# A change to a kernel

A Trainium2 kernel in raw Bass. Each change is traced through the code before it is run; then its result is given, and at the end why.

## The inputs

From the reference program:

~~~python
kernel_name = 'mk_gnn_ffn_d1_gnn_r8_cb85c2'
~~~

The reference program's inputs, by name, type and shape:

~~~text
x: float32 [384, 1024]
src: int32 [6144]
dst: int32 [6144]
edge_type_5: int32 [6144]
L0_gnn_edge_type_weights: float32 [4]
L0_gnn_wq: float32 [1024, 1024]
L0_gnn_bq: float32 [1024]
L0_gnn_wk: float32 [1024, 1024]
L0_gnn_bk: float32 [1024]
L0_gnn_wv: float32 [1024, 1024]
L0_gnn_bv: float32 [1024]
L0_gnn_wiq: float32 [1024, 1024]
L0_gnn_biq: float32 [1024]
L0_gnn_wik: float32 [1024, 1024]
L0_gnn_bik: float32 [1024]
L0_gnn_wiv: float32 [1024, 1024]
L0_gnn_biv: float32 [1024]
L0_gnn_wo: float32 [1024, 1024]
L0_gnn_bo: float32 [1024]
L0_ffn_q_w: float32 [1024, 1024]
L0_ffn_k_w: float32 [1024, 1024]
L0_ffn_v_w: float32 [64, 1024, 128]
L0_ffn_o_w: float32 [64, 128, 1024]
L0_ffn_sel_v_w: float32 [64, 1024]
L0_ffn_sel_o_w: float32 [64, 1024]
L0_ffn_route_scale: float32 [1]
~~~

## The kernel

This version passes the check below. Parts that the changes do not touch are left out, as marked.

~~~python
import concourse.bass as bass
from concourse import mybir
from contextlib import ExitStack
P = 128
N = 384
NT = N // P
D = 1024
KT = D // P
HALF = D // 2
EDGES = 6144
CHUNKS = EDGES // P
GD = 64
PAIRS = D // P
FH = 8
FE = 8
GROUPS = 2 * FH
EPS = 1e-5
GNN_SCALE = 1.0 / 8.0
FFN_SCALE = float(P) ** -0.5
NO_EDGE = -(2.0 ** 120)
RING = 3
U_PAIR = 3 * PAIRS
U_WO = U_PAIR + 3 * PAIRS
U_ROUTER = U_WO + 8
U_HEAD = U_ROUTER + 1
SLOTS = 8
SLOT_TILES = SLOTS * P
LANE = 32
DIRECT = SLOTS
COPIES = 15
COPY_BUFS = 10
EXPERTS = 24
def ring_order():
    for h in range(FH):
        yield "q", h
        yield "k", h
        for i in range(8):
            yield "v", h, i
    for i in range(8):
        yield "d", i
# ... lines 41 to 54 left out
PLACE = {name: U_HEAD + n for n, name in enumerate(laid_out())}
UNITS = U_HEAD + len(PLACE)
R = {name: U_HEAD + n for n, name in enumerate(ring_order())}
assert U_ROUTER % RING == 2
LN_BANKS = (6, 7, 3, 4, 5, 0)
WO_BANKS = ((3, 4, 5), (0, 1, 2))
LN_STEPS = 2 * NT
RF = 2
VF = ((2, 3, 4), (0, 1, 2))
SF = TF = (5, 6, 7)
YF = ((3, 4), (5, 6))
OF_LAST = ((7, 5, 6), (0, 3, 4))
STAGES = SLOTS
SOLO = 3
PIECE = CHUNKS // PAIRS
REPEATED = 2.0 ** 20
def q_bank(h):
    return 3 if h == 1 else 1
def k_bank(h):
    return 1 if h == 1 else 7
def context_bank(h):
    return 2 if h else 0
def turned_bank(h):
    return 0 if h else 1
def act_rows(n):
    return n // SLOTS * (SLOTS + SOLO) + n % SLOTS + min(n % SLOTS, SOLO)
def dve_rows(n):
    return n // SLOTS * (SLOTS - SOLO) + max(n % SLOTS - SOLO, 0)
def landed(h):
    return 16 * h
def dve_copies(h, r):
    return 8 * h + r + 1
def act_copies(h, r):
    return 7 * h + min(r + 1, 7)
class Tally:
    def __init__(self, sem):
        self.sem, self.n, self.turns = sem, 0, 0
    def add(self, instruction):
        instruction.then_inc(self.sem, 1)
        self.n += 1
    def value(self):
        return self.turns + self.n
    def enter(self, turn, per_turn):
        self.start, self.per_turn = self.n, per_turn
        self.turns = turn * per_turn
    def leave(self, turns):
        assert self.n - self.start == self.per_turn, (self.n - self.start, self.per_turn)
        self.n, self.turns = self.start + self.per_turn * turns, 0
def gnn_switch_kernel(nc, x_in, units, biases, bo, edge_type_weights, route_scale, edge_cols, src_row, dst_row, out):
    fp32, f32r, bf16 = mybir.dt.float32, mybir.dt.float32r, mybir.dt.bfloat16
    fp16, int32 = mybir.dt.float16, mybir.dt.int32
    ALU, ACT, AX = mybir.AluOpType, mybir.ActivationFunctionType, mybir.AxisListType.X
    ctx = ExitStack()
    with ctx:
        def sb(name, shape, dt):
            return ctx.enter_context(nc.sbuf_tensor(name, shape, dt))
        def sem(name):
            return ctx.enter_context(nc.semaphore(name))
# ... lines 113 to 140 left out
        normed = scratch[:, 3072:6144].rearrange("p (t d) -> p t d", t=NT)
        rows = scratch[:, 0:2 * PIECE * P].bitcast(int32).rearrange("p (a n) -> p a n", a=2)
        keys = scratch[:, 1536:1536 + PIECE * P]
        same = scratch[:, 3072:3072 + PIECE * (PIECE + 1) * P // 4].bitcast(bf16)
        later = scratch[:, 2304:2304 + PIECE * P]
        picked = scratch[:, 5424:5424 + 4 * CHUNKS].rearrange("p (k c) -> p k c", k=4)
        S = scratch[:, 0:6 * N].rearrange("p (t n) -> p t n", t=6)
# ... lines 148 to 151 left out
        F = scratch[:, 3072:3072 + NT * N].rearrange("p (t n) -> p t n", t=NT)
# ... lines 153 to 157 left out
        slots = scratch[:, 0:SLOTS * P].rearrange("p (a d) -> p a d", a=SLOTS)
# ... lines 159 to 162 left out
        ident = sb("ident", [P, P], fp32)
# ... lines 164 to 196 left out
        row = sb("row", [P, 1], fp32)
# ... lines 198 to 202 left out
        bank = [ctx.enter_context(nc.psum_tensor(f"bank{i}", [P, 512], fp32)) for i in range(8)]
        slots_dram = nc.dram_tensor("slots_scratch", (SLOT_TILES, P), fp32).ap()
        sums_dram = nc.dram_tensor("sums_scratch", (2 * N, D), fp32).ap()
        mask_dram = nc.dram_tensor("mask_scratch", (N * N, 1), fp32).ap()
# ... lines 207 to 210 left out
        x0_landed = sem("x0_landed")
        x_landed = [sem(f"x_landed{t}") for t in range(NT)]
# ... lines 213 to 215 left out
        normed_T, hT_hi_done, hT_lo_done = sem("normed_T"), sem("hT_hi_done"), sem("hT_lo_done")
# ... lines 217 to 228 left out
        scores_done, max_ready, exp_done, norm_done = (sem("scores_done"), sem("max_ready"), sem("exp_done"),
                                                       sem("norm_done"))
        probs_T, pT_done = sem("probs_T"), sem("pT_done")
# ... lines 232 to 240 left out
        slots_T, gcT_act, gcT_dve = sem("slots_T"), sem("gcT_act"), sem("gcT_dve")
# ... lines 242 to 249 left out
        f_probs_T, f_pT_hi, f_pT_lo = sem("f_probs_T"), sem("f_pT_hi"), sem("f_pT_lo")
# ... lines 251 to 255 left out
        def out_part(table, n):
            return table[:, n // 2 * 2:n // 2 * 2 + 2, n % 2 * HALF:(n % 2 + 1) * HALF]
        def stage(i):
            if i < 3:
                return y_rows[(3, 1, 2)[i]]
            return x[:, i - 3, :] if i < 6 else y_more[:, i - 6, :]
        def turned(chunk):
            return bank[(7, 6)[chunk]][:]
# ... lines 264 to 268 left out
        def _(sp):
            def load_x(t):
                sp.dma_start(x[:, t, :], x_tiles[:, t, :]).then_inc(x_landed[t], 16)
            def load_first(s):
                sp.dma_start(w_raw[:, s, :], units[s]).then_inc(raw_landed[s], 16)
            for f in range(2):
                cols = slice(f * HALF, (f + 1) * HALF)
                sp.dma_start(x[:, 0, cols], x_tiles[:, 0, cols]).then_inc((x0_landed, x_landed[0])[f], 16)
            load_x(1)
            load_x(2)
            load_first(0)
            load_first(1)
            sp.dma_start(rows[:, 0, :], src_row[0].partition_broadcast(P)).then_inc(rows_landed, 16)
            sp.dma_start(rows[:, 1, :], dst_row[0].partition_broadcast(P)).then_inc(rows_landed, 16)
            load_first(2)
            sp.dma_start(bo_row, bo.partition_broadcast(P)).then_inc(bo_landed, 16)
# ... lines 285 to 305 left out
            def load_unit(*name):
                r = R[name]
                sp.wait_ge(lo_ready[r % RING], r // RING)
                sp.dma_start(w_raw[:, r % RING, :], units[PLACE[name]]).then_inc(raw_landed[r % RING], 16)
            def load_out(h, n):
                if n == 0 and h:
                    sp.wait_ge(y_done, SLOTS * h)
                sp.dma_start(out_part(o_raw, n),
                             units[PLACE["o", h, n]].rearrange("p (k n) -> p k n", k=2)).then_inc(o_landed, 16)
            def load_slots(h):
                sp.wait_ge(gated_rows_landed, 16 * 6 * (h + 1))
                if h:
                    sp.wait_ge(slots_T, 2 * h)
                sp.dma_start(slots, slots_dram.rearrange("(a p) d -> p a d", p=P)).then_inc(slots_landed, 16)
            load_unit("q", 0)
            load_unit("k", 0)
# ... lines 322 to 343 left out
            def load_sums(n):
                if n == 0:
                    for b in range(STAGES):
                        sp.wait_ge(y_landed[b], landed(FH - 1))
                dst = x[:, n, :] if n < NT else y_rows[n - NT]
                sp.dma_start(dst, sums_dram[n * P:(n + 1) * P, :]).then_inc(sums_landed[n % NT], 16)
            for i in range(3, 7):
                load_unit("d", i)
# ... lines 352 to 363 left out
        def _(pool):
            pool.memset(minus_half[:], -0.5).then_inc(pool_consts, 1)
            pool.memset(ident[:], 0.0).then_inc(pool_step, 1)
            pool.wait_ge(pool_step, 1)
            pool.affine_select(out=ident[:], in_=ident[:], compare_op=ALU.not_equal, fill=1.0, base=0,
                               pattern=[[-1, P]], channel_multiplier=1).then_inc(pool_consts, 1)
            def rstds_of(turn, first, end):
                for t in range(first, end):
                    n = turn * NT + t + 1
                    pool.wait_ge(var_ready, n)
                    pool.tensor_tensor(rstd[:, t:t + 1], var_eps[:, t:t + 1], minus_half[:],
                                       ALU.pow).then_inc(pool_step, 1)
                    pool.wait_ge(pool_step, 3 + turn + n)
                    pool.tensor_tensor(shift[:, t:t + 1], neg_mean[:, t:t + 1], rstd[:, t:t + 1],
                                       ALU.mult).then_inc(rstd_ready, 1)
            def make_lo(u, s):
                pool.wait_ge(hi_ready, u + 1)
                pool.tensor_tensor(w_lo[:, s, :], w_raw[:, s, :], w_hi[:, s, :].bitcast(fp32),
                                   ALU.subtract).then_inc(lo_ready[s], 1)
            def scatter(cells, values, landed):
                pool.indirect_dma_start(out=mask_dram, out_offset=bass.IndirectOffsetOnAxis(ap=cells, axis=0),
                                        in_=values, in_offset=None, bounds_check=N * N - 1,
                                        oob_is_err=False).then_inc(landed, 16)
            pool.memset(later, 1.0).then_inc(pool_step, 1)
            pool.memset(no_edge, NO_EDGE).then_inc(pool_step, 1)
# ... lines 389 to 428 left out
            def lo_of(*name):
                r = R[name]
                s = r % RING
                pool.wait_ge(hi_ready, r + 1)
                pool.tensor_tensor(w_lo[:, s, :], w_raw[:, s, :], w_hi[:, s, :].bitcast(fp32),
                                   ALU.subtract).then_inc(lo_ready[s], 1)
            def scatter_rows(h, k, t):
                if k == 0 and t == 0:
                    pool.wait_ge(gated_rows_ready, 6 * (h + 1))
                    if h == 0:
                        pool.wait_ge(slots_known, 2)
                        pool.wait_ge(zeros_landed, 32)
                    else:
                        pool.wait_ge(slots_landed, 16 * h)
                c = (k * NT + t) * FH + h
                pool.indirect_dma_start(out=slots_dram, out_offset=bass.IndirectOffsetOnAxis(ap=slot_of[:, c:c + 1], axis=0),
                                        in_=gated_rows[:, k, t, :], in_offset=None, bounds_check=SLOT_TILES - 1,
                                        oob_is_err=False).then_inc(gated_rows_landed, 16)
            def add_rows(h, i):
                n = h * SLOTS + i
# ... lines 449 to 458 left out
                pool.indirect_dma_start(out=sums_dram, out_offset=bass.IndirectOffsetOnAxis(ap=row_of[:, h, i:i + 1], axis=0),
                                        in_=stage(i), in_offset=None, bounds_check=2 * N - 1,
                                        oob_is_err=False, compute_op=ALU.add).then_inc(y_landed[i], 16)
            lo_of("q", 0)
            lo_of("k", 0)
# ... lines 464 to 483 left out
                    lo_of("k", h + 1)
                else:
                    lo_of("d", 0)
                    lo_of("d", 1)
                for i in range(SLOTS):
                    add_rows(h - 1, i)
            for i in range(3, 8):
                lo_of("d", i)
        @block.scalar
        def _(act):
            act.wait_ge(pool_consts, 1)
            act.activation(warm[:], minus_half[:], ACT.Exp).then_inc(act_warm, 1)
            act.dma_start(edge[:], edge_cols).then_inc(edge_landed, 16)
            for dst, src in ((etw[:], edge_type_weights.partition_broadcast(P)), (bias[:], biases),
                             (rs[:], route_scale.partition_broadcast(P))):
                act.dma_start(dst, src).then_inc(consts_landed, 16)
            def hi_at(base, step, per):
                first, turn = base
                u = first + step
                s = u % RING
                landed = 16 * (u // RING + 1)
                act.wait_ge(raw_landed[s], turn * (16 * per // RING) + landed)
                act.wait_ge(unit_used, turn * per + (u - (RING - 1)))
                act.activation(w_hi[:, s, :], w_raw[:, s, :], ACT.Copy).then_inc(hi_ready, 1)
            def hi_fixed(u, fresh=False):
                s = u % RING
                act.wait_ge(raw_landed[s], 16 * (u // RING + 1))
                if not fresh:
                    act.wait_ge(unit_used, u - (RING - 1))
                act.activation(w_hi[:, s, :], w_raw[:, s, :], ACT.Copy).then_inc(hi_ready, 1)
            def normalise(turn, t):
                act.wait_ge(rstd_ready, turn * NT + t + 1)
                act.activation(normed[:, t, :], x[:, t, :], ACT.Identity, scale=rstd[:, t:t + 1],
                               bias=shift[:, t:t + 1]).then_inc(normed_ready, 1)
            def hT_his(turn, t):
                for f in range(2):
                    n = 2 * t + f
                    act.wait_ge(normed_T, turn * LN_STEPS + n + 1)
                    act.activation(hT_hi[:, 4 * f:4 * f + 4, t * P:(t + 1) * P],
                                   bank[LN_BANKS[n]][:].rearrange("p (k n) -> p k n", k=4),
                                   ACT.Copy).then_inc(hT_hi_done, 1)
            def load_rows(piece_words):
                act.dma_start(rows[:, 0, :], src_row[piece_words].partition_broadcast(P)).then_inc(rows_landed, 16)
                act.dma_start(rows[:, 1, :], dst_row[piece_words].partition_broadcast(P)).then_inc(rows_landed, 16)
            normalise(0, 0)
            normalise(0, 1)
# ... lines 530 to 551 left out
            def q2_hi_of(turn, b):
                act.wait_ge(unit_used, U_PAIR + 1 + turn * 3)
                act.activation(q2_hi[:], bank[6][:, 0:N], ACT.Identity, bias=b).then_inc(q2_hi_done, 1)
            def k2_hi_of(turn, b, at=6):
                act.wait_ge(unit_used, U_PAIR + 2 + turn * 3)
                act.activation(k2_hi[:], bank[at][:, 0:N], ACT.Identity, bias=b).then_inc(k2_hi_done, 1)
            def v2_of(pair):
                act.wait_ge(v2_back, pair + 1)
                act.activation(v2, bank[7][:, 0:N].rearrange("p (t d) -> p t d", t=NT), ACT.Copy).then_inc(v2_done, 1)
            def pT_of(pair, head, group=None):
                banks = NT * (head if group is None else group)
                for m in range(NT):
                    act.wait_ge(probs_T, pair * 6 + NT * head + m + 1)
                    act.activation(pT[:, head, m, :], bank[banks + m][:, 0:N], ACT.Copy).then_inc(pT_done, 1)
            def exp_of(pair, head):
                act.wait_ge(max_ready, pair * 2 + head + 1)
                for t in range(NT):
                    c = NT * head + t
                    act.activation(S[:, c, :], S[:, c, :], ACT.Exp, bias=neg_mx[:, c:c + 1],
                                   accum_out=row_sum[:, c:c + 1]).then_inc(exp_done, 1)
            def oT_hi_of(pair, at):
                act.wait_ge(pair_out, pair + 1)
                act.activation(oT_hi[:, at, :], bank[7][:, 0:N], ACT.Copy).then_inc(oT_hi_done, 1)
            q2_hi_of(0, bias[:, 3, 0:1])
# ... lines 576 to 614 left out
            act.activation(route[:, 0].rearrange("p g e -> p (g e)"), bank[RF][:, 0:N], ACT.Exp,
                           scale=-1.0).then_inc(router_exp, 1)
            def f_hi_of(dst, b, done, need):
                act.wait_ge(unit_used, need)
                act.activation(dst[:], bank[b][:, 0:N], ACT.Copy).then_inc(done, 1)
            def f_exp_of(head):
                if head > 1:
                    act.wait_ge(y_landed[0], landed(head - 1))
                for t in range(NT):
                    act.wait_ge(f_max, head * NT + t + 1)
                    act.activation(F[:, t, :], bank[SF[t]][:, 0:N], ACT.Exp, bias=neg_mx[:, t:t + 1],
                                   scale=FFN_SCALE, accum_out=row_sum[:, t:t + 1]).then_inc(f_exp, 1)
            def fv_hi_of(head):
                act.wait_ge(v_gated, head * 6 + 6)
                act.activation(v2_hi[:], v_sum, ACT.Copy).then_inc(fv_hi_done, 1)
            def f_pT_hi_of(head, banks=TF):
                for m in range(NT):
                    act.wait_ge(f_probs_T, head * NT + m + 1)
                    act.activation(pT_hi[:, m, :], bank[banks[m]][:, 0:N], ACT.Copy).then_inc(f_pT_hi, 1)
            def context_of(head):
                act.wait_ge(f_context, head + 1)
                act.activation(context, bank[context_bank(head)][:, 0:N], ACT.Copy).then_inc(context_ready, 1)
            def hi_ring(*name):
                r = R[name]
                s = r % RING
                act.wait_ge(raw_landed[s], 16 * (r // RING + 1))
                act.wait_ge(unit_used, r - (RING - 1))
                act.activation(w_hi[:, s, :], w_raw[:, s, :], ACT.Copy).then_inc(hi_ready, 1)
            copy_register = [act.alloc_register(f"act_copy{n}") for n in range(COPIES // 2)]
            copy_value = [None] * (COPIES // 2)
            def copy_experts(h):
                act.wait_ge(experts_known, 3)
                act.load(copy_register, over_at[0:1, h, 16:16 + COPIES // 2])
                for n in range(COPIES // 2):
                    copy_value[n] = act.snap(copy_register[n], min_val=0, max_val=(FE - 1) * D, guaranteed_mod_val=0,
                                             out_of_modulus=D)
            def copy_out(h, m):
                if m == 1:
                    act.wait_ge(o_landed, 16 * 8 * (h + 1))
                    if h:
                        act.wait_ge(y_done, SLOTS * h)
                if m >= COPY_BUFS:
                    act.wait_ge(y_done, SLOTS * h + (m - COPY_BUFS) // 2 + 1)
                act.activation(copied[:, m % COPY_BUFS, :], late[:, bass.ds(copy_value[m // 2], D)],
                               ACT.Copy).then_inc(copied_act, 1)
            def q_hi(h):
                f_hi_of(q2_hi, q_bank(h), fq_hi_done, R["q", h] + 1)
            def k_hi(h):
                f_hi_of(k2_hi, k_bank(h), fk_hi_done, R["k", h] + 1)
            def gcT_of(h):
                act.wait_ge(slots_T, 2 * h + 1)
                act.activation(gcT[:, 0, :], turned(0), ACT.Copy).then_inc(gcT_act, 1)
            def y_out(h, i, f):
                n = h * SLOTS + i
                act.wait_ge(y_done, n + 1)
                if f == 0:
                    if h:
                        act.wait_ge(y_landed[i], landed(h))
                    elif i == 3:
                        act.wait_ge(x_stored, 16)
                act.activation(stage(i)[:, f * HALF:(f + 1) * HALF], bank[YF[i % 2][f]][:],
                               ACT.Copy).then_inc(y_act, 1)
            def gc_hi_of(e):
                act.wait_ge(gated_T, e + 1)
                act.activation(hT_hi[:, e, :], bank[1 + e % 2][:, 0:N], ACT.Copy).then_inc(gc_hi_done, 1)
# ... lines 680 to 737 left out
        def _(dve):
            step = Tally(dve_step)
            def settled():
                dve.wait_ge(step.sem, step.value())
            def layer_stats(t, f):
                step.add(dve.bn_stats(stats[:, t, f, :], x[:, t, f * HALF:(f + 1) * HALF]))
            def layer_moments(t):
                settled()
                step.add(dve.bn_aggr(moments[:, t, :], stats[:, t].rearrange("p f s -> p (f s)")))
                settled()
                step.add(dve.tensor_scalar(neg_mean[:, t:t + 1], moments[:, t, 0:1], -1.0, None, ALU.mult))
                dve.tensor_scalar(var_eps[:, t:t + 1], moments[:, t, 1:2], EPS, None, ALU.add).then_inc(var_ready, 1)
            def hT_los(turn, t):
                for f in range(2):
                    n = 2 * t + f
                    dve.wait_ge(hT_hi_done, turn * LN_STEPS + n + 1)
                    to = (slice(None), slice(4 * f, 4 * f + 4), slice(t * P, (t + 1) * P))
                    dve.tensor_tensor(hT_lo[to], bank[LN_BANKS[n]][:].rearrange("p (k n) -> p k n", k=4),
                                      hT_hi[to].bitcast(fp32), ALU.subtract).then_inc(hT_lo_done, 1)
            dve.wait_ge(x0_landed, 16)
            layer_stats(0, 0)
            dve.wait_ge(x_landed[0], 16)
            layer_stats(0, 1)
            layer_moments(0)
            dve.wait_ge(edge_landed, 16)
            step.add(dve.tensor_copy(key[:], edge[:, 1, :]))
            step.add(dve.tensor_scalar(code[:], edge[:, 2, :], 3.0, None, ALU.add))
            settled()
            step.add(dve.scalar_tensor_tensor(key[:], edge[:, 0, :], float(N), key[:], ALU.mult, ALU.add))
            step.add(dve.tensor_scalar(code[:], code[:], 3, None, ALU.bitwise_and))
            settled()
            step.add(dve.tensor_copy(kind[:], code[:]))
            for t in range(1, NT):
                dve.wait_ge(x_landed[t], 16)
                layer_stats(t, 0)
                layer_stats(t, 1)
                layer_moments(t)
            dve.wait_ge(consts_landed, 16 * 3)
            dve.scalar_tensor_tensor(etw_abs[:], etw[:], -1.0, etw[:], ALU.mult, ALU.max).then_inc(etw_abs_ready, 1)
            dve.wait_ge(rstd_ready, NT)
            dve.tensor_scalar(normed[:, NT - 1, :], x[:, NT - 1, :], moments[:, NT - 1, 0:1], rstd[:, NT - 1:NT],
                              ALU.subtract, ALU.mult).then_inc(last_normed, 1)
            for t in range(NT):
                hT_los(0, t)
            def make_lo(turn, s):
                dve.wait_ge(hi_ready, turn * RING + (s + 1))
                dve.tensor_tensor(w_lo[:, s, :], w_raw[:, s, :], w_hi[:, s, :].bitcast(fp32),
                                  ALU.subtract).then_inc(lo_ready[s], 1)
            make_lo(0, 1)
            dve.wait_ge(etw_exp, 1)
            dve.tensor_scalar(w8[:], w8[:], 1.0, None, ALU.add).then_inc(etw_exp1, 1)
            def qkv_lo_of(j, i, dst, hi):
                dve.wait_ge(qkv_hi_done, j * 3 + i + 1)
                dve.scalar_tensor_tensor(dst[:, j, :], bank[i][:, 0:N], bias[:, i, bass.ds(j, 1)],
                                         hi[:, j, :].bitcast(fp32), ALU.add, ALU.subtract).then_inc(qkv_lo_done, 1)
            def key_row(j):
                dve.wait_ge(rows_landed, j * 32 + 32)
                dve.scalar_tensor_tensor(keys, rows[:, 0, :], float(N), rows[:, 1, :], ALU.mult,
                                         ALU.add).then_inc(keys_made, 1)
            def repeats(j, first, end):
                dve.wait_ge(keys_made, j + 1)
                for c in range(first, end):
                    at, wide = j * PIECE + c, (PIECE - c) * P
                    start = wide * (PIECE - c - 1) // 2
                    step.add(dve.scalar_tensor_tensor(same[:, start:start + wide], keys[:, c * P:PIECE * P],
                                                      key[:, bass.ds(at, 1)], later[:, 0:wide],
                                                      ALU.is_equal, ALU.mult, accum_out=dup[:, bass.ds(at, 1)]))
            def cells_of(j):
                of_j = bass.ds(j * PIECE, PIECE)
                settled()
                dve.scalar_tensor_tensor(cell[:, of_j], dup[:, of_j], REPEATED, key[:, of_j], ALU.mult,
                                         ALU.add).then_inc(cells_ready, 1)
            def add_bo(j):
                of_j = bass.ds(j * P, P)
                dve.tensor_tensor(x[:, :, of_j], x[:, :, of_j],
                                  bo_row[:, of_j].unsqueeze(1).to_broadcast([P, NT, P]), ALU.add).then_inc(bo_added, 1)
# ... lines 814 to 851 left out
            make_lo(PAIRS, 2)
            def split_lo(dst, src, hi, b, done):
                if b is None:
                    dve.tensor_tensor(dst, src, hi.bitcast(fp32), ALU.subtract).then_inc(done, 1)
                else:
                    dve.scalar_tensor_tensor(dst, src, b, hi.bitcast(fp32), ALU.add, ALU.subtract).then_inc(done, 1)
            def max_of(pair, head):
                for t in range(NT):
                    c = NT * head + t
                    dve.wait_ge(scores_done, pair * 6 + 2 * t + head + 1)
                    step.add(dve.memset(holds[:, c:c + 1], 0.0))
                    dve.wait_ge(mask_landed, 16)
                    step.add(dve.tensor_tensor_reduce(S[:, c, :], bank[c][:, 0:N], mask8[:, t, :], scale=GNN_SCALE,
                                                      scalar=-3e38, op0=ALU.add, op1=ALU.max,
                                                      accum_out=mx[:, c:c + 1]))
                settled()
                dve.tensor_scalar(neg_mx[:, NT * head:NT * head + NT], mx[:, NT * head:NT * head + NT], -1.0, None,
                                  ALU.mult).then_inc(max_ready, 1)
            def norm_of(pair, head):
                cs = slice(NT * head, NT * head + NT)
                dve.wait_ge(exp_done, pair * 6 + NT * head + NT)
                step.add(dve.reciprocal(inv_sum[:, cs], row_sum[:, cs]))
                settled()
                for c in range(NT * head, NT * head + NT):
                    dve.tensor_scalar(S[:, c, :], S[:, c, :], inv_sum[:, c:c + 1], None,
                                      ALU.mult).then_inc(norm_done, 1)
            def v2T_of(pair, b):
                dve.wait_ge(unit_used, pair * 3 + (U_PAIR + 3))
                dve.tensor_scalar(v2T, bank[7][:, 0:N], b, None, ALU.add).then_inc(v2T_ready, 1)
            def q2_lo_of(pair, b):
                dve.wait_ge(q2_hi_done, pair + 1)
                split_lo(q2_lo[:], bank[6][:, 0:N], q2_hi[:], b, q2_lo_done)
            def k2_lo_of(pair, b, at=6):
                dve.wait_ge(k2_hi_done, pair + 1)
                split_lo(k2_lo[:], bank[at][:, 0:N], k2_hi[:], b, k2_lo_done)
            def oT_lo_of(pair, at):
                dve.wait_ge(oT_hi_done, pair + 1)
                split_lo(oT_lo[:, at, :], bank[7][:, 0:N], oT_hi[:, at, :], None, oT_lo_done)
            dve.wait_ge(rows_landed, 32 * (PAIRS + 1))
# ... lines 891 to 909 left out
            def add_gnn(f, t):
                dve.tensor_tensor(x[:, t, f * HALF:(f + 1) * HALF], bank[WO_BANKS[f][t]][:, 0:HALF],
                                  x[:, t, f * HALF:(f + 1) * HALF], ALU.add).then_inc(out_added, 1)
# ... lines 913 to 932 left out
            G = NT * GROUPS
            probs, ranked, pick1, rest, pick2 = (route[:, a] for a in range(5))
            top1, top2, rank, total, scale1, scale2 = (best[:, a, :] for a in range(6))
            def spread(a):
                return a.unsqueeze(2).to_broadcast([P, G, FE])
# ... lines 938 to 974 left out
            def of_outputs(a):
                return a.rearrange("p (t g) e -> p t g e", t=NT)[:, :, FH:GROUPS, :]
# ... lines 977 to 991 left out
            def copy_ranks():
                dve.wait_ge(ranks_done, 1)
                dve.tensor_copy(ranks, bank[3][:, 0:4 * FH * FE]).then_inc(ranks_copied, 1)
# ... lines 995 to 1021 left out
            def find_codes():
                for k, pick in ((0, pick1), (1, pick2)):
                    part = chosen_code[:, k * NT * FH:(k + 1) * NT * FH].rearrange("p (t g) -> p t g", t=NT)
                    step.add(dve.tensor_tensor(part_of, of_outputs(pick), coded, ALU.mult))
                    settled()
                    step.add(dve.tensor_reduce(part, part_of, AX, ALU.add))
                    settled()
# ... lines 1029 to 1082 left out
            def f_lo_of(dst, hi, b, hi_done, lo_done, head):
                dve.wait_ge(hi_done, head + 1)
                split_lo(dst[:], bank[b][:, 0:N], hi[:], None, lo_done)
            def gate_copy(head):
                step.add(dve.tensor_copy(v_gate[:], gates[:, :, bass.ds(head * FE, FE)]))
# ... lines 1088 to 1105 left out
            def f_max_of(head):
                for t in range(NT):
                    dve.wait_ge(f_scores, head * NT + t + 1)
                    step.add(dve.tensor_reduce(mx[:, t:t + 1], bank[SF[t]][:, 0:N], AX, ALU.max))
                    settled()
                    dve.tensor_scalar(neg_mx[:, t:t + 1], mx[:, t:t + 1], -FFN_SCALE, None,
                                      ALU.mult).then_inc(f_max, 1)
            def f_norm_of(head):
                dve.wait_ge(f_exp, head * NT + NT)
                step.add(dve.reciprocal(inv_sum[:, 0:NT], row_sum[:, 0:NT]))
                settled()
                for t in range(NT):
                    dve.tensor_scalar(F[:, t, :], F[:, t, :], inv_sum[:, t:t + 1], None,
                                      ALU.mult).then_inc(f_norm, 1)
            def fv_lo_of(head):
                dve.wait_ge(fv_hi_done, head + 1)
                split_lo(v2_lo[:], v_sum, v2_hi[:], None, fv_lo_done)
            def f_pT_lo_of(head, banks=TF):
                for m in range(NT):
                    dve.wait_ge(f_pT_hi, head * NT + m + 1)
                    split_lo(pT_lo[:, m, :], bank[banks[m]][:, 0:N], pT_hi[:, m, :], None, f_pT_lo)
            def lo_of(*name):
                r = R[name]
                s = r % RING
                dve.wait_ge(hi_ready, r + 1)
                dve.tensor_tensor(w_lo[:, s, :], w_raw[:, s, :], w_hi[:, s, :].bitcast(fp32),
                                  ALU.subtract).then_inc(lo_ready[s], 1)
            copy_register = [dve.alloc_register(f"dve_copy{n}") for n in range(DIRECT)]
            copy_value = [None] * DIRECT
            def copy_experts(h):
                dve.load(copy_register, over_at[0:1, h, DIRECT:2 * DIRECT])
                for n in range(DIRECT):
                    copy_value[n] = dve.snap(copy_register[n], min_val=0, max_val=(FE - 1) * D, guaranteed_mod_val=0,
                                             out_of_modulus=D)
            def copy_out(h, m):
                if m == 0:
                    dve.wait_ge(o_landed, 16 * 8 * (h + 1))
                    if h:
                        dve.wait_ge(y_done, SLOTS * h)
                if m >= COPY_BUFS:
                    dve.wait_ge(y_done, SLOTS * h + (m - COPY_BUFS) // 2 + 1)
                dve.tensor_copy(copied[:, m % COPY_BUFS, :], late[:, bass.ds(copy_value[m // 2], D)]).then_inc(copied_dve, 1)
            def q_lo(h):
                f_lo_of(q2_lo, q2_hi, q_bank(h), fq_hi_done, fq_lo_done, h)
            def k_lo(h):
                f_lo_of(k2_lo, k2_hi, k_bank(h), fk_hi_done, fk_lo_done, h)
            def of_head(table, h):
                return table.rearrange("p (c g) -> p c g", g=FH)[:, :, h]
# ... lines 1154 to 1166 left out
            def find_rows(h):
                dve.wait_ge(rows_found, h + 1)
                step.add(dve.tensor_scalar(in_tile[:, 0, :], bank[5][:, SLOTS:2 * SLOTS], float(P), 1024.0, ALU.mult,
                                           ALU.add))
                settled()
                dve.tensor_tensor(row_of[:, h, :], in_tile[:, 0, :], bank[5][:, 0:SLOTS],
                                  ALU.add).then_inc(rows_known, 1)
            def gcT_of(h):
                dve.wait_ge(slots_T, 2 * h + 2)
                dve.tensor_copy(gcT[:, 1, :], turned(1)).then_inc(gcT_dve, 1)
            def y_out(h, i):
                dve.wait_ge(y_done, h * SLOTS + i + 1)
                if h:
                    dve.wait_ge(y_landed[i], landed(h))
                elif i == 3:
                    dve.wait_ge(x_stored, 16)
                dve.tensor_copy(stage(i)[:, HALF:D], bank[YF[i % 2][1]][:]).then_inc(y_dve, 1)
            def gate_rows_of(h):
                dve.wait_ge(context_T, h + 1)
                if h:
                    dve.wait_ge(gated_rows_landed, 16 * 6 * h)
                for k in range(2):
                    scale_of = best[:, 4 + k, :].rearrange("p (t g) -> p t g", t=NT)
                    for t in range(NT):
                        dve.tensor_scalar(gated_rows[:, k, t, :], bank[turned_bank(h)][:, t * P:(t + 1) * P],
                                          scale_of[:, t, FH + h:FH + h + 1], None, ALU.mult).then_inc(gated_rows_ready, 1)
            def add_out_tile(f, t, banks):
                dve.tensor_tensor(x[:, t, f * HALF:(f + 1) * HALF], bank[banks[t]][:, 0:HALF],
                                  x[:, t, f * HALF:(f + 1) * HALF], ALU.add).then_inc(out_added, 1)
            def add_out(f, need, banks):
                dve.wait_ge(unit_used, need)
                for t in range(NT):
                    add_out_tile(f, t, banks)
# ... lines 1200 to 1254 left out
            def gate_context(e):
                if e == 0:
                    dve.wait_ge(context_T, FH)
                    dve.wait_ge(gated_rows_landed, 16 * 6 * (FH - 1))
                if e >= 2:
                    dve.wait_ge(gated_T, e - 1)
                c = (GROUPS - 1) * FE + e
                dve.tensor_tensor(gated[:, e % 2, :].rearrange("p (t d) -> p t d", t=NT),
                                  bank[turned_bank(FH - 1)][:, 0:N].rearrange("p (t d) -> p t d", t=NT),
                                  gates[:, :, c:c + 1].to_broadcast([P, NT, P]), ALU.mult).then_inc(gated_ready, 1)
            def gc_lo_of(e):
                dve.wait_ge(gc_hi_done, e + 1)
                split_lo(hT_lo[:, e, :], bank[1 + e % 2][:, 0:N], hT_hi[:, e, :], None, gc_lo_done)
            def add_sums(t):
                dve.wait_ge(sums_landed[t], 32)
                dve.tensor_tensor(x[:, t, :], x[:, t, :], y_rows[t], ALU.add).then_inc(sums_added, 1)
# ... lines 1271 to 1293 left out
        def _(pe):
            def three(dst, a_hi, a_lo, b_hi, b_lo, first, last):
                pe.matmul(dst, a_hi, b_hi, start=first, stop=False)
                pe.matmul(dst, a_hi, b_lo, start=False, stop=False)
                return pe.matmul(dst, a_lo, b_hi, start=False, stop=last)
            def unit_ready(turns, u):
                pe.wait_ge(lo_ready[u % RING], turns + (u // RING + 1))
                return u % RING
            def column_unit(turns, u, dst, b_hi, b_lo):
                s = unit_ready(turns, u)
                for k in range(KT):
                    c = slice(k * P, (k + 1) * P)
                    last = three(dst[:, 0:N], w_hi[:, s, c], w_lo[:, s, c], b_hi[:, k, :], b_lo[:, k, :], k == 0,
                                 k == KT - 1)
                last.then_inc(unit_used, 1)
            def row_unit(turns, u, banks, a_hi, a_lo, i, third=None, second_half=None):
                s = unit_ready(turns, u)
                for kk in range(2):
# ... lines 1312 to 1321 left out
                last.then_inc(unit_used, 1)
            def closing_row_unit(u, banks, a_hi, a_lo):
                s = unit_ready(0, u)
                for t in range(NT):
                    tok = slice(t * P, (t + 1) * P)
                    for kk in range(2):
                        c = slice(kk * HALF, (kk + 1) * HALF)
                        k = 6 + kk
                        last = three(bank[banks[t]][:, 0:HALF], a_hi[:, k, tok], a_lo[:, k, tok], w_hi[:, s, c],
                                     w_lo[:, s, c], False, k == KT - 1)
                    last.then_inc(unit_used if t == NT - 1 else tile_done, 1)
            def turn(dst, src):
                return pe.transpose(dst, src, ident[:])
            def normed_turns(turns, t):
                if turns == 0 and t == NT - 1:
                    pe.wait_ge(last_normed, 1)
                else:
                    pe.wait_ge(normed_ready, turns * (NT - 1) + t + 1)
                for f in range(2):
                    n = 2 * t + f
                    for kk in range(4):
                        k = 4 * f + kk
                        last = turn(bank[LN_BANKS[n]][:, kk * P:(kk + 1) * P], normed[:, t, k * P:(k + 1) * P])
                    last.then_inc(normed_T, 1)
            pe.wait_ge(pool_consts, 2)
            for t in range(NT):
                normed_turns(0, t)
            pe.wait_ge(hT_lo_done, LN_STEPS)
            for i in range(3):
                column_unit(0, i, bank[i], hT_hi, hT_lo)
            with pe.Fori(1, PAIRS) as j:
                for i in range(3):
                    pe.wait_ge(qkv_lo_done, j * 3 + (i - 2))
                    column_unit(j, i, bank[i], hT_hi, hT_lo)
            def scores_of(pair):
                pe.wait_ge(q2_lo_done, pair + 1)
                pe.wait_ge(k2_lo_done, pair + 1)
                for t in range(NT):
                    tok = slice(t * P, (t + 1) * P)
                    for n, (a, b) in enumerate(((q2_hi, k2_hi), (q2_hi, k2_lo), (q2_lo, k2_hi))):
                        for head in range(2):
                            p = slice(GD * head, GD * head + GD)
                            last = pe.matmul(bank[NT * head + t][:, 0:N], a[p, tok], b[p, :], start=n == 0,
                                             stop=n == 2)
                            if n == 2:
                                last.then_inc(scores_done, 1)
            def probs_of(pair, head, group=None):
                banks = NT * (head if group is None else group)
                pe.wait_ge(norm_done, pair * 6 + NT * head + NT)
                for m in range(NT):
                    for t in range(NT):
                        last = turn(bank[banks + m][:, t * P:(t + 1) * P],
                                    S[:, NT * head + t, m * P:(m + 1) * P])
                    last.then_inc(probs_T, 1)
            def values_back(pair):
                pe.wait_ge(v2T_ready, pair + 1)
                for t in range(NT):
                    last = turn(bank[7][:, t * P:(t + 1) * P], v2T[:, t * P:(t + 1) * P])
                last.then_inc(v2_back, 1)
            def attend(pair):
                pe.wait_ge(v2_done, pair + 1)
                pe.wait_ge(pT_done, pair * 6 + 6)
                for m in range(NT):
                    for head in range(2):
                        p = slice(GD * head, GD * head + GD)
                        last = pe.matmul(bank[7][p, 0:N], v2[:, m, p], pT[:, head, m, :], start=m == 0,
                                         stop=m == NT - 1)
                last.then_inc(pair_out, 1)
# ... lines 1390 to 1393 left out
            pe.wait_ge(qkv_lo_done, PAIRS * 3)
            s = unit_ready(0, U_PAIR + 2)
            for k in range(KT):
                c = slice(k * P, (k + 1) * P)
                last = three(bank[7][:, 0:N], w_hi[:, s, c], w_lo[:, s, c], vT_hi[:, k, :], vT_lo[:, k, :], k == 0,
                             k == KT - 1)
                if k == 2:
                    scores_of(0)
            last.then_inc(unit_used, 1)
            with pe.Fori(1, PAIRS) as j:
                pe.wait_ge(k2_lo_done, j)
                column_unit(j, U_PAIR, bank[6], qT_hi, qT_lo)
                values_back(j - 1)
                probs_of(j - 1, 0)
                probs_of(j - 1, 1)
                pe.wait_ge(q2_lo_done, j + 1)
                column_unit(j, U_PAIR + 1, bank[6], kT_hi, kT_lo)
                attend(j - 1)
                scores_of(j)
                pe.wait_ge(oT_lo_done, j)
                column_unit(j, U_PAIR + 2, bank[7], vT_hi, vT_lo)
            def project(n, second_half=None):
                row_unit(0, U_WO + n, WO_BANKS[n // 4], oT_hi, oT_lo, n % 4,
                         second_half=second_half)
            pe.wait_ge(max_ready, PAIRS * 2)
            project(0)
            probs_of(PAIRS - 1, 0)
# ... lines 1421 to 1442 left out
            def router(t):
                pe.wait_ge(hT_lo_done, LN_STEPS + 2 * t + 2)
                tok = slice(t * P, (t + 1) * P)
                for k in range(KT):
                    c = slice(k * P, (k + 1) * P)
                    s = U_ROUTER % RING
                    last = three(bank[RF][:, tok], hT_hi[:, k, tok], hT_lo[:, k, tok], w_hi[:, s, c], w_lo[:, s, c],
                                 k == 0, k == KT - 1)
                return last
# ... lines 1452 to 1458 left out
            def value_unit(h, i):
                g = i // 4
                third = (v_gated, h * 6 + 1) if g else None
                row_unit(0, R["v", h, i], VF[g], hT_hi, hT_lo, i % 4, third)
            def f_scores_of(head):
                pe.wait_ge(fq_lo_done, head + 1)
                pe.wait_ge(fk_lo_done, head + 1)
                for t in range(NT):
                    tok = slice(t * P, (t + 1) * P)
                    three(bank[SF[t]][:, 0:N], q2_hi[:, tok], q2_lo[:, tok], k2_hi[:], k2_lo[:], True,
                          True).then_inc(f_scores, 1)
            def f_probs_of(head, banks=TF):
                pe.wait_ge(f_norm, head * NT + NT)
                for m in range(NT):
                    for t in range(NT):
                        last = turn(bank[banks[m]][:, t * P:(t + 1) * P], F[:, t, m * P:(m + 1) * P])
                    last.then_inc(f_probs_T, 1)
            def f_attend(head):
                pe.wait_ge(fv_lo_done, head + 1)
                for m in range(NT):
                    pe.wait_ge(f_pT_lo, head * NT + m + 1)
                    last = three(bank[context_bank(head)][:, 0:N], v2_hi[:, m, :],
                                 v2_lo[:, m, :], pT_hi[:, m, :], pT_lo[:, m, :], m == 0, m == NT - 1)
                last.then_inc(f_context, 1)
            def context_turns(h):
                pe.wait_ge(context_ready, h + 1)
                for t in range(NT):
                    last = turn(bank[turned_bank(h)][:, t * P:(t + 1) * P], context[:, t * P:(t + 1) * P])
                last.then_inc(context_T, 1)
            def rank_outputs():
                pe.wait_ge(chosen_ready, 1)
                pe.wait_ge(ffn_consts, 10)
                pe.wait_ge(v_gated, NT)
                groups = FH * FE
                for t in range(NT):
                    for before in range(t + 1):
                        pe.matmul(bank[3][:, t * groups:(t + 1) * groups], ahead if before == t else ones,
                                  chosen[:, before, :], start=before == 0, stop=before == t)
                for t in range(NT):
                    last = pe.matmul(bank[3][:, NT * groups:(NT + 1) * groups], ones, chosen[:, t, :], start=t == 0,
                                     stop=t == NT - 1)
                last.then_inc(ranks_done, 1)
            def slot_turns(h, chunk):
                for j in range(4):
                    last = turn(turned(chunk)[:, j * P:(j + 1) * P], slots[:, 4 * chunk + j, :])
                last.then_inc(slots_T, 1)
            def rows_of_slots(h):
                pe.wait_ge(hots_ready, 2 * (h + 1))
                for c in range(6):
                    last = pe.matmul(bank[5][:, 0:2 * SLOTS], hot_row[:, c, :], hot_tile[:, c, :], start=c == 0,
                                     stop=c == 5)
                last.then_inc(rows_found, 1)
            direct_register = [pe.alloc_register(f"direct{n}") for n in range(DIRECT)]
            direct_value = [None] * DIRECT
            def direct_experts(h):
                pe.wait_ge(experts_known, 3)
                pe.load(direct_register, over_at[0:1, h, 0:DIRECT])
                for n in range(DIRECT):
                    direct_value[n] = pe.snap(direct_register[n], min_val=0, max_val=(FE - 1) * D, guaranteed_mod_val=0,
                                              out_of_modulus=D)
# ... lines 1519 to 1546 left out
            def gated_turns(e):
                pe.wait_ge(gated_ready, e + 1)
                if e >= 2:
                    pe.wait_ge(gc_lo_done, e - 1)
                for t in range(NT):
                    last = turn(bank[1 + e % 2][:, t * P:(t + 1) * P], gated[:, e % 2, t * P:(t + 1) * P])
                last.then_inc(gated_T, 1)
# ... lines 1554 to 1570 left out
            for h in range(1, FH):
# ... lines 1572 to 1580 left out
                    context_turns(0)
                f_scores_of(h)
                for i in range(1, 4):
                    value_unit(h, i)
                f_probs_of(h)
                value_unit(h, 4)
                value_unit(h, 5)
                if h == 1:
                    value_unit(h, 6)
                pe.wait_ge(f_pT_lo, NT * (h + 1))
                pe.wait_ge(slots_landed, 16 * h)
                pe.wait_ge(gated_rows_ready, 6 * h)
                for chunk in range(2):
                    slot_turns(h - 1, chunk)
                if h > 1:
                    value_unit(h, 6)
                value_unit(h, 7)
                rows_of_slots(h - 1)
                direct_experts(h - 1)
                for r in range(4):
                    output_round(h - 1, r)
                f_attend(h)
                output_round(h - 1, 4)
                context_turns(h)
                for r in range(5, SLOTS):
                    output_round(h - 1, r)
# ... lines 1607 to 1642 left out
def kernel(**inputs):
# ... lines 1644 to 1649 left out
    def column_units(w):
        o = w.shape[0] // P
        return w.reshape(o, P, KT, P).transpose(0, 3, 2, 1).reshape(o, P, D)
    def row_units(w):
        o = w.shape[1] // HALF
        return w.reshape(4, 2, P, o, HALF).transpose(3, 0, 2, 1, 4).reshape(o * 4, P, D)
    def by_turns(*lots):
        return np.stack(lots, axis=1).reshape(-1, P, D)
# ... lines 1658 to 1686 left out
    args = [nc.dram_tensor(f"in_{name}", v.shape, mybir.dt.from_np(v.dtype), kind="ExternalInput").ap()
            for name, v in arrays.items()]
    out = nc.dram_tensor("out_x", (N, D), mybir.dt.float32, kind="ExternalOutput").ap()
# ... lines 1690 to 1693 left out
~~~

## The check

Each version is built for the chip and then run in the instruction-level simulator with its race detector on. The run must end, and the outputs must be finite and agree with the reference within bounds. A version can fail by a data race, a semaphore race, a deadlock, NaN or inf, wrong values, a read of memory that it has not written, or a refusal by the build. The simulator fills memory that was never written with NaN and refuses most reads of bytes that still belong to an earlier tile.

## Change 1, to the kernel above

~~~diff
--- before.py
+++ after.py
@@ -1332,17 +1332,36 @@
                     last.then_inc(unit_used if t == NT - 1 else tile_done, 1)
             def turn(dst, src):
                 return pe.transpose(dst, src, ident[:])
+            def turn_half(dst, src, g):
+                rows = slice(g * GD, (g + 1) * GD)
+                return pe.transpose(dst[:, rows], src[rows, :], ident[rows, rows])
+            def turn_two(first, second):
+                for (to_a, from_a), (to_b, from_b) in zip(first, second):
+                    turn_half(to_a, from_a, 0)
+                    turn_half(to_b, from_b, 1)
+                for (to_a, from_a), (to_b, from_b) in zip(first, second):
+                    first_done = turn_half(to_a, from_a, 1)
+                    second_done = turn_half(to_b, from_b, 0)
+                return first_done, second_done
+            def turn_three(to, of):
+                for step in range(3 * NT - 1):
+                    lower, upper, t = step % 3, (step + 2) % 3, step // 3
+                    turn_half(to(lower, t), of(lower, t), 0)
+                    bank_0_done = turn_half(to(upper, t), of(upper, t), 1)
+                bank_1_done = turn_half(to(1, NT - 1), of(1, NT - 1), 1)
+                bank_2_done = turn_half(to(2, NT - 1), of(2, NT - 1), 0)
+                return bank_0_done, bank_1_done, bank_2_done
             def normed_turns(turns, t):
                 if turns == 0 and t == NT - 1:
                     pe.wait_ge(last_normed, 1)
                 else:
                     pe.wait_ge(normed_ready, turns * (NT - 1) + t + 1)
-                for f in range(2):
-                    n = 2 * t + f
-                    for kk in range(4):
-                        k = 4 * f + kk
-                        last = turn(bank[LN_BANKS[n]][:, kk * P:(kk + 1) * P], normed[:, t, k * P:(k + 1) * P])
-                    last.then_inc(normed_T, 1)
+                first, second = ([(bank[LN_BANKS[2 * t + f]][:, kk * P:(kk + 1) * P],
+                                   normed[:, t, (4 * f + kk) * P:(4 * f + kk + 1) * P]) for kk in range(4)]
+                                 for f in range(2))
+                first_done, second_done = turn_two(first, second)
+                first_done.then_inc(normed_T, 1)
+                second_done.then_inc(normed_T, 1)
             pe.wait_ge(pool_consts, 2)
             for t in range(NT):
                 normed_turns(0, t)
@@ -1365,14 +1384,13 @@
                                              stop=n == 2)
                             if n == 2:
                                 last.then_inc(scores_done, 1)
-            def probs_of(pair, head, group=None):
+            def probs_of(pair, head, group=None, normed_before=False):
                 banks = NT * (head if group is None else group)
-                pe.wait_ge(norm_done, pair * 6 + NT * head + NT)
-                for m in range(NT):
-                    for t in range(NT):
-                        last = turn(bank[banks + m][:, t * P:(t + 1) * P],
-                                    S[:, NT * head + t, m * P:(m + 1) * P])
-                    last.then_inc(probs_T, 1)
+                if not normed_before:
+                    pe.wait_ge(norm_done, pair * 6 + NT * head + NT)
+                for done in turn_three(lambda m, t: bank[banks + m][:, t * P:(t + 1) * P],
+                                       lambda m, t: S[:, NT * head + t, m * P:(m + 1) * P]):
+                    done.then_inc(probs_T, 1)
             def values_back(pair):
                 pe.wait_ge(v2T_ready, pair + 1)
                 for t in range(NT):
@@ -1403,9 +1421,10 @@
             with pe.Fori(1, PAIRS) as j:
                 pe.wait_ge(k2_lo_done, j)
                 column_unit(j, U_PAIR, bank[6], qT_hi, qT_lo)
+                pe.wait_ge(norm_done, (j - 1) * 6 + 2 * NT)
                 values_back(j - 1)
-                probs_of(j - 1, 0)
-                probs_of(j - 1, 1)
+                probs_of(j - 1, 0, normed_before=True)
+                probs_of(j - 1, 1, normed_before=True)
                 pe.wait_ge(q2_lo_done, j + 1)
                 column_unit(j, U_PAIR + 1, bank[6], kT_hi, kT_lo)
                 attend(j - 1)
@@ -1469,10 +1488,9 @@
                           True).then_inc(f_scores, 1)
             def f_probs_of(head, banks=TF):
                 pe.wait_ge(f_norm, head * NT + NT)
-                for m in range(NT):
-                    for t in range(NT):
-                        last = turn(bank[banks[m]][:, t * P:(t + 1) * P], F[:, t, m * P:(m + 1) * P])
-                    last.then_inc(f_probs_T, 1)
+                for done in turn_three(lambda m, t: bank[banks[m]][:, t * P:(t + 1) * P],
+                                       lambda m, t: F[:, t, m * P:(m + 1) * P]):
+                    done.then_inc(f_probs_T, 1)
             def f_attend(head):
                 pe.wait_ge(fv_lo_done, head + 1)
                 for m in range(NT):
@@ -1498,10 +1516,12 @@
                     last = pe.matmul(bank[3][:, NT * groups:(NT + 1) * groups], ones, chosen[:, t, :], start=t == 0,
                                      stop=t == NT - 1)
                 last.then_inc(ranks_done, 1)
-            def slot_turns(h, chunk):
-                for j in range(4):
-                    last = turn(turned(chunk)[:, j * P:(j + 1) * P], slots[:, 4 * chunk + j, :])
-                last.then_inc(slots_T, 1)
+            def slot_turns(h):
+                first, second = ([(turned(chunk)[:, j * P:(j + 1) * P], slots[:, 4 * chunk + j, :]) for j in range(4)]
+                                 for chunk in range(2))
+                first_done, second_done = turn_two(first, second)
+                first_done.then_inc(slots_T, 1)
+                second_done.then_inc(slots_T, 1)
             def rows_of_slots(h):
                 pe.wait_ge(hots_ready, 2 * (h + 1))
                 for c in range(6):
@@ -1590,8 +1610,7 @@
                 pe.wait_ge(f_pT_lo, NT * (h + 1))
                 pe.wait_ge(slots_landed, 16 * h)
                 pe.wait_ge(gated_rows_ready, 6 * h)
-                for chunk in range(2):
-                    slot_turns(h - 1, chunk)
+                slot_turns(h - 1)
                 if h > 1:
                     value_unit(h, 6)
                 value_unit(h, 7)
~~~

### Trace

1. The hunks, in order.
 - New helpers `turn_half`, `turn_two`, `turn_three`: each 128x128 transpose becomes two 64-row transposes, interleaved over two or three PSUM banks.
 - `normed_turns`: one `turn_two` over `LN_BANKS[2t]`, `LN_BANKS[2t+1]`, with two increments of `normed_T`.
 - `probs_of`: one `turn_three` over `banks..banks+2`, reading `S`, three increments of `probs_T`, and an optional skip of the `norm_done` wait.
 - The pair `Fori`: one `norm_done` wait, `(j - 1) * 6 + 2 * NT`, placed before `values_back(j - 1)`.
 - `f_probs_of`: `turn_three` over `TF`, reading `F`, incrementing `f_probs_T`.
 - `slot_turns(h)`: `turn_two` over banks 7 and 6, reading `slots`, incrementing `slots_T` twice. The calling loop over chunks goes.

2. Are the operands of `turn_half` legal? For g=1, `rows` is 64:128. `src[rows, :]` is [64, 128] at partition 64, and `ident[rows, rows]` is the 64x64 diagonal block at the same partition. The output `dst[:, rows]` is [128, 64], columns 64:128. The result is `src[64:128, :].T`, exactly columns 64:128 of the full transpose, and g=0 gives the rest. Row tiles at 0 and 64 are already used by `scores_of` with `a[p, tok], b[p, :]`. All dtypes are fp32, and 64 fp32 columns stay inside one bank. `ident` is awaited through `pe.wait_ge(pool_consts, 2)`, so no new name is read early.

3. Could a transpose's start flag damage the half written before it? The Trainium skill states that `first_mm` clears written-bits over the bank and quadrants, not data. The two halves use disjoint columns, and nothing accumulates onto a transposed tile. The old code already put three or four transposes into one bank. The data survives.

4. `turn_three` coverage, with L = half 0 and U = half 1, and `range(8)`.
 - step 0: L0 t0, U2 t0. Step 1: L1 t0, U0 t0. Step 2: L2 t0, U1 t0.
 - steps 3 to 5: the same with t1.
 - step 6: L0 t2, U2 t2. Step 7: L1 t2, U0 t2.
 - tail: U1 t2, L2 t2.
 That is 18 halves, each of the nine tiles receiving L and U once. The final writes are U0 for bank 0 (step 7), U1 for bank 1 and L2 for bank 2, which are the instructions returned. Three increments per call match the old three, in bank order 0, 1, 2, so `pair * 6 + NT * head + m + 1` still names bank m.

5. Can the two row tiles write one bank at once? The Trainium skill warns that TensorE writes from different row tiles into one bank x quadrant collide and that software must keep them apart; it also states that matmuls start and end in program order. Start of a call: L0, U2, L1, U0. U0 starts no earlier than L1, and L1 reuses row tile 0, which L0 has finished streaming. The middle: U2 t0, L1, U0, L2 t0; L2 starts after U0 on row tile 1, which follows U2. Last: L1 t2, U0 t2, U1 t2; U1 follows U0 on row tile 1, and U0 cannot end before L1. Then L2 t2 has U2 t2 four places before it, with U0 and U1 on that row tile in between. Neighbours that can overlap always have different banks.

6. `turn_two`: the first loop gives A0 B1, four times; the second gives A1 B0, four times. Inside a loop each bank has one row tile only. At the seam, A0(3), B1(3), A1(0), B0(0): A1(0) must follow B1(3) on row tile 1, and B1(3) ends no earlier than A0(3). B0(0) starts no earlier than A1(0), hence after B1(3). The equal 64-column lengths help here too. `first_done` is the last write of A and `second_done` the last of B, so the increments keep their order and meaning.

7. Seams between calls. `normed_turns` uses banks (6,7), (3,4), (5,0), all different. In the pair loop, `values_back` is full height in bank 7, head 0 uses 0..2 and head 1 uses 3..5. After them `column_unit` in bank 6 has K=128 and covers both row tiles. After `f_probs_of` and `slot_turns` come full-height units. No half-height write meets a bank just written by another row tile.

8. Is some bank or source now touched earlier than a wait allows? The old bodies held at most one wait, at their head, and none between tiles, so interleaving moves no write before a wait. For `f_probs_of`, `f_norm` at `head * NT + NT` follows all three exps that read `SF`. For slots, `f_pT_lo`, `slots_landed` and `gated_rows_ready` are all awaited before the call; `f_pT_lo` at `NT * (h + 1)` means banks 5, 6, 7 are drained. A reader started by the first increment reads bank A while the PE finishes bank B, a different bank.

9. Does skipping waits in `probs_of` lose an order? For head 1 at j=1 the old value was 0*6+3+3 = 6; the new wait is 0*6+6 = 6. At j=4: 24 both ways. At j=7: 42 both ways. Head 0's smaller wait (j=1: 3) is implied. `probs_of(PAIRS - 1, 0)` keeps the default and its wait.

10. Does the earlier wait close a cycle? `values_back(j - 1)` and head 0's turns now stand behind head 1's normalisation. `norm_of(pair, 1)` needs `exp_done`, which needs `max_ready`, which needs `scores_done` and the mask; none of these needs `v2_back` or `probs_T`. A cycle would need ACT to issue `v2_of` or `pT_of(pair, 0)` before `exp_of(pair, 1)`, or DVE to do something similar. The loops that call these are left out, so this cannot be fully settled; no printed line makes the cycle.

11. Callers and counts. `slot_turns(h - 1)` runs for h=1..7, giving 14 increments; readers want 2h+1 and 2h+2. Head 7 goes through `gate_context`, so no printed use needs another call. The generator unpacked into `first, second` evaluates at once with the current t, and the lambdas are consumed inside the same call.

12. Weighing: coverage, increments, operands and bank separation all hold. The riskiest new access is two row tiles sharing one bank, closed by the alternation in `lower, upper, t = step % 3, (step + 2) % 3, step // 3` together with program-order starts. A strict detector of row-tile writes, and the unseen ACT order behind the moved wait, remain as doubts. The forecast is a pass.

Verdict before the run: it passes the check (chance of passing: 77 in 100).

### Result

The version failed with a data race.

~~~text
PsumBankConflict: PSUM bank conflict (core 0): PE WRITE(bank6) and the earlier PE WRITE(bank6) both use PSUM bank 6, partitions 0-31, and nothing orders them: the earlier instruction is PE instruction #7 and engine PE is only synchronized with PE instructions through #0. PSUM collision: two Tensor Engine matmuls from different row tiles (stationary operands at SBUF partitions 0 and 64, tiling mode 64x128) write the same PSUM bank quadrant (partitions 0-127 and 0-127) without ordering. The PE array runs different row tiles of one tiling mode concurrently; on trn2 this is NRT error 1004 (PSUM_COLLISION) at 4 or more fp32 columns per matmul and silently wrong sums at 1-2 columns.
Prior Instruction I-4640 :  PE Matmult out=[dt.float32@bank6_set+384:[[512, 128], [1, 64]]] in=[dt.float32@ident_set:[[128, 64], [1, 64]], dt.float32@scratch_set+3456:[[6144, 64], [1, 128]]] start_tensor_calc=True stop_tensor_calc=True is_transpose=True tile_size=(64, 128) tile_position=(0, 0) 
Current Instruction I-4642 :  PE Matmult out=[dt.float32@bank6_set+64:[[512, 128], [1, 64]]] in=[dt.float32@ident_set+8256:[[128, 64], [1, 64]], dt.float32@scratch_set+396288:[[6144, 64], [1, 128]]] start_tensor_calc=True stop_tensor_calc=True is_transpose=True tile_size=(64, 128) tile_position=(64, 0) 
~~~

## Trying a fix

Both instructions are PE writes of bank6. Offset 384 of the prior I-4640 and scratch 3456 = 3072 + 384 name tile kk=3, rows 0; offset 64 of the current I-4642 and 396288 = 64 * 6144 + 3072 name tile 0, rows 64. So this is the seam between the two loops of `turn_two`, in `normed_turns(0, 0)`. Steps 5 and 6 took start order for protection, but row tiles run concurrently and queue order does not separate their writes to one bank. `turn_three` changes row tile per bank at nearly every step and has the same fault. A repair can put a PE wait on completion, or an explicit drain, at each change. Grouping `turn_three` into three phases needs two waits and finishes banks in order 0, 1, 2. `Tally` carries the count through the pair loop, at four per turn.

~~~diff
--- before.py
+++ after.py
@@ -230,4 +230,5 @@
                                                        sem("norm_done"))
         probs_T, pT_done = sem("probs_T"), sem("pT_done")
+        row_halves_done = sem("row_halves_done")
         pair_out = sem("pair_out")
         oT_hi_done, oT_lo_done, bo_added = sem("oT_hi_done"), sem("oT_lo_done"), sem("bo_added")
@@ -1336,8 +1337,13 @@
                 rows = slice(g * GD, (g + 1) * GD)
                 return pe.transpose(dst[:, rows], src[rows, :], ident[rows, rows])
+            row_halves = Tally(row_halves_done)
+            def swap_row_tiles(last):
+                row_halves.add(last)
+                pe.wait_ge(row_halves.sem, row_halves.value())
             def turn_two(first, second):
                 for (to_a, from_a), (to_b, from_b) in zip(first, second):
                     turn_half(to_a, from_a, 0)
-                    turn_half(to_b, from_b, 1)
+                    seam = turn_half(to_b, from_b, 1)
+                swap_row_tiles(seam)
                 for (to_a, from_a), (to_b, from_b) in zip(first, second):
                     first_done = turn_half(to_a, from_a, 1)
@@ -1345,11 +1351,13 @@
                 return first_done, second_done
             def turn_three(to, of):
-                for step in range(3 * NT - 1):
-                    lower, upper, t = step % 3, (step + 2) % 3, step // 3
-                    turn_half(to(lower, t), of(lower, t), 0)
-                    bank_0_done = turn_half(to(upper, t), of(upper, t), 1)
-                bank_1_done = turn_half(to(1, NT - 1), of(1, NT - 1), 1)
-                bank_2_done = turn_half(to(2, NT - 1), of(2, NT - 1), 0)
-                return bank_0_done, bank_1_done, bank_2_done
+                done = []
+                for a, b, g in ((1, 0, 0), (0, 2, 0), (1, 2, 1)):
+                    if done:
+                        swap_row_tiles(done[-1])
+                    for t in range(NT):
+                        a_done = turn_half(to(a, t), of(a, t), g)
+                        b_done = turn_half(to(b, t), of(b, t), 1 - g)
+                    done += [a_done, b_done]
+                return done[2], done[4], done[5]
             def normed_turns(turns, t):
                 if turns == 0 and t == NT - 1:
@@ -1420,4 +1428,5 @@
             last.then_inc(unit_used, 1)
             with pe.Fori(1, PAIRS) as j:
+                row_halves.enter(j - 1, 4)
                 pe.wait_ge(k2_lo_done, j)
                 column_unit(j, U_PAIR, bank[6], qT_hi, qT_lo)
@@ -1432,4 +1441,5 @@
                 pe.wait_ge(oT_lo_done, j)
                 column_unit(j, U_PAIR + 2, bank[7], vT_hi, vT_lo)
+            row_halves.leave(PAIRS - 1)
             def project(n, second_half=None):
                 row_unit(0, U_WO + n, WO_BANKS[n // 4], oT_hi, oT_lo, n % 4,
~~~

Every bank now changes row tile only after a wait on the last half issued before the change, and two halves side by side always name different banks. The waited instruction never carries a reader's increment. Two `probs_of` calls give four counts per turn, as `enter` states. New risks are one more semaphore and a left-out caller inside another loop. The earlier `norm_done` wait could still close a cycle that this failure hid. A pass is more likely than not. Chance of passing: 72 in 100.

The patched version passed the check.

The pass confirms that completion waits where a bank changes row tile satisfy the check, and the `assert` in `leave` held at four per turn. No run tested the `turn_three` regrouping alone, and the patched version was not run on a chip. The patch cures the fault and keeps the split. It gives up overlap at one point of each `turn_two` call and two of each `turn_three` call. One sentence above is too broad: at the first change in `turn_three` the neighbouring halves both write bank 0, and the wait stands between them. That the first `turn_three` had the same fault is read from the code, since the message names only `turn_two`. Calls in left-out lines rest on the pass alone.

## Why change 1 failed

The rule stands in the message and in the Trainium skill: different row tiles may not access one PSUM bank at the same time, and software has to synchronise them. It counts bank and quadrant, so disjoint columns do not help.

Before the change, `turn` used the full `ident[:]`, so no transpose was split into row tiles.

For a chip the case is unclear: the collisions that the skill reports need accesses that overlap in time, and here another matmul stands between the pair.

The trace in hindsight. Step 6 went wrong. It visited the exact seam and closed it with "A1(0) must follow B1(3) on row tile 1, and B1(3) ends no earlier than A0(3)". It took following B1(3) for waiting until it had finished. The fill of one matmul can overlap the drain of the one before, and different row tiles run concurrently, so the order of starts and ends does not stand in for a wait on completion.

Step 5 quoted the rule that software must keep row tiles apart, then rested `turn_three` on the same argument. Step 12 counted bank separation among the things that hold, and named "A strict detector of row-tile writes" only as a doubt.

The printed code showed it: no `wait_ge` stands between the loops of `turn_two`, while `scores_of` gives its two row tiles separate banks, `bank[NT * head + t]`. The patched version passed with the moved `norm_done` wait still in place, so step 10's doubt about a cycle did not come true.

To carry over. When a change splits PE work into row tiles, list for each PSUM bank and quadrant which row tiles of one tiling mode write it; where two do, look between them for a semaphore wait that covers the completion of the earlier write, or an explicit drain, and do not count queue order or an intervening matmul as either.
